# Ordering waits around the source-index shift in the adjacency build and the per-step scale update in the two-layer graph network kernel

A Trainium2 kernel in raw Bass, reviewed for correctness before it was run.

## The reference

~~~python
import numpy as np
import jax
import jax.numpy as jnp
def _softmax(x, axis=-1):
    return jax.nn.softmax(x, axis=axis)
def _gelu(x):
    return jax.nn.gelu(x, approximate=True)
def _silu(x):
    return jax.nn.silu(x)
def _sigmoid(x):
    return jax.nn.sigmoid(x)
def _layernorm(x, axis=-1, eps=1e-05):
    m = jnp.mean(x, axis=axis, keepdims=True)
    v = jnp.var(x, axis=axis, keepdims=True)
    return (x - m) / jnp.sqrt(v + eps)
def _scatter_add(tgt, idx, src, axis=0):
    return tgt.at[idx].add(src)
def _segment_sum(src, seg, n):
    return jax.ops.segment_sum(src, seg, n)
kernel_name = 'mk_gnn_preln_d2_gnn_r32_c5fe02'
def setup_inputs(seed: int=0):
    np.random.seed(seed)
    _w = jnp.asarray
    def _rec_inputs():
        import jax
        import jax.numpy as jnp
        _gk = jax.random.key(seed)
        x = -0.0003713 + 1 * jax.random.normal(jax.random.fold_in(_gk, 1), (3125, 128), jnp.float32)
        src = jax.random.randint(jax.random.fold_in(_gk, 2), (50000,), 0, 3125, jnp.int32)
        dst = jnp.minimum((3125 * jax.random.uniform(jax.random.fold_in(_gk, 3), (50000,)) ** 2.0).astype(jnp.int32), 99999)
        _o = jnp.argsort(dst, stable=True)
        src = src[_o]
        dst = dst[_o]
        return (x, src, dst)
    x, src, dst = _rec_inputs()
    def _L0_gnn_setup():
        import jax, jax.numpy as jnp
        import numpy as np
        N_NODES = 3125
        N_EDGES = 20000
        IN_FEATS = 128
        OUT_FEATS = 128
        key = jax.random.key(seed)
        k1, k2, k3, k4, k5 = jax.random.split(key, 5)
        feature = jax.random.normal(k1, (N_NODES, IN_FEATS), dtype=jnp.float32)
        src = jax.random.randint(k2, (N_EDGES,), 0, N_NODES, dtype=jnp.int64)
        dst = jax.random.randint(k3, (N_EDGES,), 0, N_NODES, dtype=jnp.int64)
        bound = 1.0 / np.sqrt(IN_FEATS)
        W = jax.random.uniform(k4, (OUT_FEATS, IN_FEATS), minval=-bound, maxval=bound, dtype=jnp.float32)
        b = jax.random.uniform(k5, (OUT_FEATS,), minval=-bound, maxval=bound, dtype=jnp.float32)
        return {'feature': feature, 'src': src, 'dst': dst, 'W': W, 'b': b}
    _L0_gnn_all = _L0_gnn_setup()
    _L0_gnn_in = {k: v for k, v in _L0_gnn_all.items() if k in ('W', 'b')}
    del _L0_gnn_all
    def _L1_gnn_setup():
        import jax, jax.numpy as jnp
        import numpy as np
        N_NODES = 50000
        N_EDGES = 25000
        IN_DIM = 128
        HID = 128
        TIME = 6.0
        STEPS = 12
        key = jax.random.key(seed)
        ks = jax.random.split(key, 8)
        gat_out = jax.random.normal(ks[0], (N_NODES, IN_DIM), dtype=jnp.float32)
        edge_index = jax.random.randint(ks[1], (2, N_EDGES), 0, N_NODES, dtype=jnp.int64)
        W_in = jax.random.normal(ks[2], (IN_DIM, HID), dtype=jnp.float32) * (1.0 / np.sqrt(IN_DIM))
        b_in = jnp.zeros((HID,), dtype=jnp.float32)
        W1 = jax.random.normal(ks[3], (HID, 2 * HID), dtype=jnp.float32) * (1.0 / np.sqrt(HID))
        b1 = jnp.zeros((2 * HID,), dtype=jnp.float32)
        W2 = jax.random.normal(ks[4], (2 * HID, HID), dtype=jnp.float32) * (1.0 / np.sqrt(2 * HID))
        b2 = jnp.zeros((HID,), dtype=jnp.float32)
        clearance = jnp.full((1,), 0.1, dtype=jnp.float32)
        return {'gat_out': gat_out, 'edge_index': edge_index, 'W_in': W_in, 'b_in': b_in, 'W1': W1, 'b1': b1, 'W2': W2, 'b2': b2, 'clearance': clearance}
    _L1_gnn_all = _L1_gnn_setup()
    _L1_gnn_in = {k: v for k, v in _L1_gnn_all.items() if k in ('W_in', 'b_in', 'W1', 'b1', 'W2', 'b2', 'clearance')}
    del _L1_gnn_all
    return {'x': x, 'src': src, 'dst': dst, 'L0_gnn_W': _L0_gnn_in['W'], 'L0_gnn_b': _L0_gnn_in['b'], 'L1_gnn_W_in': _L1_gnn_in['W_in'], 'L1_gnn_b_in': _L1_gnn_in['b_in'], 'L1_gnn_W1': _L1_gnn_in['W1'], 'L1_gnn_b1': _L1_gnn_in['b1'], 'L1_gnn_W2': _L1_gnn_in['W2'], 'L1_gnn_b2': _L1_gnn_in['b2'], 'L1_gnn_clearance': _L1_gnn_in['clearance']}
def reference(x, src, dst, L0_gnn_W, L0_gnn_b, L1_gnn_W_in, L1_gnn_b_in, L1_gnn_W1, L1_gnn_b1, L1_gnn_W2, L1_gnn_b2, L1_gnn_clearance):
    import jax
    import jax.numpy as jnp
    def _L0_gnn_ref(feature, src, dst, W, b):
        import jax, jax.numpy as jnp
        import numpy as np
        N_NODES = 3125
        N_EDGES = 20000
        IN_FEATS = 128
        OUT_FEATS = 128
        msgs = feature[src]
        h = jax.ops.segment_sum(msgs, dst, num_segments=N_NODES)
        return h @ W.T + b
    def _L1_gnn_ref(gat_out, edge_index, W_in, b_in, W1, b1, W2, b2, clearance):
        import jax, jax.numpy as jnp
        import numpy as np
        N_NODES = 50000
        N_EDGES = 25000
        IN_DIM = 128
        HID = 128
        TIME = 6.0
        STEPS = 12
        N = gat_out.shape[0]
        dt = TIME / STEPS
        src, dst = (edge_index[0], edge_index[1])
        h = jnp.tanh(gat_out @ W_in + b_in)
        deg = jax.ops.segment_sum(jnp.ones((src.shape[0],), dtype=h.dtype), dst, num_segments=N)
        deg = jnp.clip(deg, 1.0, None)[:, None]
        decay = jax.nn.relu(clearance)
        def step(h, _):
            agg = jax.ops.segment_sum(h[src], dst, num_segments=N) / deg
            diff = jnp.tanh(jax.nn.gelu(agg @ W1 + b1, approximate=False) @ W2 + b2)
            h = h + (diff - decay * h) * dt
            return (h, None)
        h, _ = jax.lax.scan(step, h, None, length=STEPS)
        return h
    edge_index = jnp.stack([src, dst])
    h = jnp.maximum(_layernorm(x, axis=-1), 0.0)
    x = x + _L0_gnn_ref(h, src, dst, L0_gnn_W, L0_gnn_b)
    h = jnp.maximum(_layernorm(x, axis=-1), 0.0)
    x = x + _L1_gnn_ref(h, edge_index, L1_gnn_W_in, L1_gnn_b_in, L1_gnn_W1, L1_gnn_b1, L1_gnn_W2, L1_gnn_b2, L1_gnn_clearance)
    return x
_drawn_inputs = setup_inputs
def setup_inputs(seed=0):
    import zlib
    import numpy as np
    out = dict(_drawn_inputs(seed))
    spreads = {'L1_gnn_b_in': (0.0, 0.1), 'L1_gnn_b1': (0.0, 0.1), 'L1_gnn_b2': (0.0, 0.1)}
    factors = {'L0_gnn_b': 6.317}
    for name, (base, spread) in spreads.items():
        noise = np.random.default_rng([zlib.crc32(name.encode()), seed]).standard_normal(out[name].shape)
        drawn = base * np.exp(spread * noise) if base else spread * noise
        out[name] = jnp.asarray(drawn.astype(out[name].dtype))
    for name, factor in factors.items():
        out[name] = (out[name] * factor).astype(out[name].dtype)
    return out
~~~

## The kernel before

This version failed with a data race:

~~~text
RaceCondition: Single-core race (core 0)
WRITE(state) without proper synchronization with prior op READ(state) which is DVE instruction #806, but this WRITE is only synchronized with DVE instructions through #804.
Prior Instruction I-192 : DVE TensorScalarPtr out=[dt.float16@state_set:R[DVE_tmp_190][[6400, 128], [1, 128]]] in=[dt.float16@state_set+3384:[[6400, 128], [1, 128]], dt.float32@state_set:R[DVE_tmp_195][[3200, 128], [1, 1]]] op0=AluOpType.is_equal reverse0=False op1=AluOpType.bypass reverse1=False apply_transpose=False is_tensor_scalar_addr=False is_scalar_tensor_tensor=False is_tensor_tensor_scan=False negate_second_output=False  update:S[s_oh]++1
Current Instruction I-199 : DVE TensorScalarPtr out=[dt.float32@state_set:[[3200, 128], [1, 391]]] in=[dt.float32@state_set:[[3200, 128], [1, 391]], -128] op0=AluOpType.add reverse0=False op1=AluOpType.bypass reverse1=False apply_transpose=False is_tensor_scalar_addr=False is_scalar_tensor_tensor=False is_tensor_tensor_scan=False negate_second_output=False  update:S[s_rel]++1
~~~

~~~python
from contextlib import ExitStack
import concourse.bass as bass
from concourse import mybir
ALU = mybir.AluOpType
ACT = mybir.ActivationFunctionType
AX = mybir.AxisListType
F32 = mybir.dt.float32
F16 = mybir.dt.float16
I32 = mybir.dt.int32
P = 128
STEPS = 12
DT = 6.0 / STEPS
EPS = 1e-5
LN_SCALE = 2.0 ** 11
CH = 512
ds = bass.ds
class Chain:
    def __init__(self, eng, sem, base=0):
        self.eng, self.sem, self.base, self.n = eng, sem, base, 0
    def __call__(self, ins):
        ins.then_inc(self.sem, 1)
        self.n += 1
        self.eng.wait_ge(self.sem, self.base + self.n)
def graph_layers_kernel(nc, x, src, dst, W0, b0, W_in, b_in, W1, b1, W2, b2, clearance, out):
    N, D = x.shape
    E = src.shape[0]
    HID = W1.shape[1]
    KT = -(-N // P)
    LASTK = N - (KT - 1) * P
    NF = N // CH
    TAIL = N - NF * CH
    TPC = CH // P
    EC = -(-E // P)
    ELAST = E - (P - 1) * EC
    NCH = NF + 1
    PW = KT * 2 * D
    assert D == P and HID == 2 * D and NF * TPC == KT - 1 and 0 < ELAST <= EC and TAIL == LASTK
    rdeg_dram = nc.dram_tensor("rdeg_scratch", [NCH, P, CH], F32, kind="Internal").ap()
    x1_dram = nc.dram_tensor("x1_scratch", [N, D], F32, kind="Internal").ap()
    def node_rows(dram, j):
        if isinstance(j, int) and j == NF:
            return dram[NF * CH:N, :]
        return dram[ds(j * CH, CH), :].rearrange("(a p) d -> p a d", p=P)
    with ExitStack() as ctx:
        def sb(name, shape, dt=F32):
            return ctx.enter_context(nc.sbuf_tensor(name, shape, dt))
        def sem(name):
            return ctx.enter_context(nc.semaphore(name))
        adj = sb("adj", [P, KT * N], F16)
        parts = sb("parts", [P, 2 * PW], F16)
        state = sb("state", [P, KT * P])
        rdeg = sb("rdeg", [P, CH])
        rdeg_tail = sb("rdeg_tail", [P, TAIL])
        agg = sb("agg", [P, CH])
        agg_tail = sb("agg_tail", [P, TAIL])
        hidden = sb("hidden", [P, 2, CH])
        erf = sb("erf", [P, CH])
        diff = sb("diff", [P, CH])
        w1 = sb("w1", [P, HID])
        w2 = sb("w2", [P, 2, D])
        w_in = sb("w_in", [P, D])
        w0t = sb("w0t", [P, D])
        b0_row = sb("b0_row", [P, D])
        ident = sb("ident", [P, P])
        b1_col = sb("b1_col", [P, 2])
        b1_erf = sb("b1_erf", [P, 2])
        b2_col = sb("b2_col", [P, 1])
        b_in_col = sb("b_in_col", [P, 1])
        decay = sb("decay", [P, 2])
        bound = sb("bound", [P, STEPS + 1])
        scale = sb("scale", [P, STEPS + 1])
        unscale = sb("unscale", [P, STEPS + 1])
        step_scale = sb("step_scale", [P, 2])
        stat = sb("stat", [P, 8, TPC])
        NPAD = N + N % 2
        onehot_dst = parts[:, 0:2 * NPAD]
        iota_dst = parts[:, 2 * NPAD:2 * NPAD + N]
        src_f = state[:, 0:EC]
        dst_f = state[:, EC:2 * EC]
        src_i = state[:, 2 * EC:3 * EC].bitcast(I32)
        dst_i = state[:, 3 * EC:4 * EC].bitcast(I32)
        onehot_src = state[:, 4 * EC:4 * EC + 128].bitcast(F16)
        iota_src = state[:, 4 * EC + 128:4 * EC + 192].bitcast(F16)
        ps = [ctx.enter_context(nc.psum_tensor(f"bank{i}", [P, CH], F32)) for i in range(8)]
        s_edges, s_w = sem("s_edges"), sem("s_w")
        s_fill, s_iota, s_const = sem("s_fill"), sem("s_iota"), sem("s_const")
        s_edge_f, s_cd = sem("s_edge_f"), sem("s_cd")
        s_w0t, s_id = sem("s_w0t"), sem("s_id")
        with nc.Block() as block:
            @block.sync
            def _(sp):
                sp.wait_ge(s_fill, 2)
                for dram, tile in ((src, src_i), (dst, dst_i)):
                    sp.dma_start(tile[0:P - 1, :], dram[0:(P - 1) * EC].rearrange("(p c) -> p c", c=EC)).then_inc(s_edges, 16)
                    sp.dma_start(tile[P - 1:P, 0:ELAST], dram[(P - 1) * EC:E].rearrange("(p c) -> p c", p=1)).then_inc(s_edges, 16)
                sp.dma_start(agg[:, 0:D], W0).then_inc(s_w, 16)
                sp.dma_start(w_in[:, :], W_in).then_inc(s_w, 16)
                sp.dma_start(w1[:, :], W1).then_inc(s_w, 16)
                sp.dma_start(w2[:, :, :], W2.rearrange("(h p) n -> p h n", p=P)).then_inc(s_w, 16)
                sp.dma_start(b0_row[:, :], b0.rearrange("(a n) -> a n", a=1).broadcast_to([P, D])).then_inc(s_w, 16)
                with nc.allow_non_contiguous_dma("bias columns"):
                    sp.dma_start(b1_col[:, :], b1.rearrange("(h p) -> p h", p=P)).then_inc(s_w, 16)
                    sp.dma_start(b2_col[:, :], b2.rearrange("(p a) -> p a", a=1)).then_inc(s_w, 16)
                    sp.dma_start(b_in_col[:, :], b_in.rearrange("(p a) -> p a", a=1)).then_inc(s_w, 16)
                    sp.dma_start(decay[:, 0:1], clearance.rearrange("(a n) -> a n", a=1).broadcast_to([P, 1])).then_inc(s_w, 16)
            @block.gpsimd
            def _(pool):
                pool.memset(src_i, -1).then_inc(s_fill, 1)
                pool.memset(dst_i, -1).then_inc(s_fill, 1)
                pool.iota(iota_dst, [[1, N]], base=-(N // 2), channel_multiplier=0,
                          allow_small_or_imprecise_dtypes=True).then_inc(s_iota, 1)
                pool.iota(iota_src, [[1, P]], base=0, channel_multiplier=0,
                          allow_small_or_imprecise_dtypes=True).then_inc(s_iota, 1)
                pool.memset(ident[:, :], 0.0).then_inc(s_id, 1)
                pool.wait_ge(s_id, 1)
                pool.affine_select(out=ident[:, :], in_=ident[:, :], compare_op=ALU.not_equal, fill=1.0, base=0,
                                   pattern=[[-1, P]], channel_multiplier=1).then_inc(s_const, 1)
            @block.vector
            def _(dve):
                link = Chain(dve, s_cd)
                dve.wait_ge(s_edges, 64)
                nc.vector.tensor_copy(src_f, src_i)
                nc.vector.tensor_copy(dst_f, dst_i).then_inc(s_edge_f, 1)
                dve.wait_ge(s_edge_f, 1)
                nc.vector.tensor_scalar(dst_f, dst_f, float(-(N // 2)), None, ALU.add).then_inc(s_edge_f, 1)
                dve.wait_ge(s_w, 9 * 16)
                nc.vector.tensor_scalar(b1_erf[:, :], b1_col[:, :], 0.5 ** 0.5, None, ALU.mult)
                nc.vector.tensor_scalar(w2[:, :, :], w2[:, :, :], 0.5, None, ALU.mult)
                link(nc.vector.tensor_scalar(decay[:, 1:2], decay[:, 0:1], 0.0, -1.0, ALU.max, ALU.mult))
                link(nc.vector.tensor_scalar(stat[:, 0, 0:1], decay[:, 1:2], DT, 1.0, ALU.mult, ALU.add))
                link(nc.vector.tensor_scalar(stat[:, 0, 1:2], stat[:, 0, 0:1], -1.0, None, ALU.mult))
                link(nc.vector.tensor_tensor(stat[:, 0, 0:1], stat[:, 0, 0:1], stat[:, 0, 1:2], ALU.max))
                link(nc.vector.memset(bound[:, 0:1], 1.0))
                for t in range(STEPS):
                    link(nc.vector.tensor_scalar(bound[:, t + 1:t + 2], bound[:, t:t + 1], stat[:, 0, 0:1], DT,
                                                 ALU.mult, ALU.add))
                link(nc.vector.tensor_scalar(unscale[:, :].bitcast(I32), bound[:, :].bitcast(I32), 0x7F800000, None,
                                             ALU.bitwise_and))
                link(nc.vector.tensor_scalar(unscale[:, :], unscale[:, :], 2.0 ** -14, None, ALU.mult))
                link(nc.vector.reciprocal(scale[:, :], unscale[:, :]))
                dve.wait_ge(s_w0t, 1)
                nc.vector.tensor_copy(w0t[:, :], ps[0][:, 0:D])
            @block.tensor
            def _(pe):
                pe.wait_ge(s_w, 9 * 16)
                pe.wait_ge(s_const, 1)
                nc.tensor.transpose(ps[0][:, 0:D], agg[:, 0:D], ident[:, :]).then_inc(s_w0t, 1)
        s_oh, s_ohused, s_full, s_evac, s_rel = (sem("s_oh"), sem("s_ohused"), sem("s_full"), sem("s_evac"),
                                                 sem("s_rel"))
        BPE = 7
        with nc.Block() as block:
            @block.vector
            def _(dve):
                with dve.Fori(0, KT) as k:
                    with dve.Fori(0, EC) as c:
                        n = k * EC + c
                        dve.wait_ge(s_ohused, n + 1)
                        nc.vector.tensor_scalar(onehot_dst[:, ds((n % 2) * NPAD, N)], iota_dst,
                                                dst_f[:, ds(c, 1)], None, ALU.is_equal)
                        nc.vector.tensor_scalar(onehot_src[:, ds((n % 2) * P, P)], iota_src, src_f[:, ds(c, 1)],
                                                None, ALU.is_equal).then_inc(s_oh, 1)
                    nc.vector.tensor_scalar(src_f, src_f, float(-P), None, ALU.add).then_inc(s_rel, 1)
                    dve.wait_ge(s_rel, k + 1)
                    dve.wait_ge(s_full, k + 1)
                    for i in range(BPE):
                        w = min(CH, N - CH * i)
                        last = nc.vector.tensor_copy(adj[:, ds(k * N + CH * i, w)], ps[i][:, 0:w])
                    last.then_inc(s_evac, 1)
            @block.tensor
            def _(pe):
                pe.sem_inc(s_ohused, 2)
                def products(k, c, start, stop):
                    n = k * EC + c
                    pe.wait_ge(s_oh, n + 1)
                    for i in range(BPE):
                        w = min(CH, N - CH * i)
                        last = nc.tensor.matmul(ps[i][:, 0:w], onehot_src[:, ds((n % 2) * P, P)],
                                                onehot_dst[:, ds((n % 2) * NPAD + CH * i, w)], start=start, stop=stop)
                    last.then_inc(s_ohused, 1)
                    return last
                with pe.Fori(0, KT) as k:
                    pe.wait_ge(s_evac, k)
                    products(k, 0, True, False)
                    with pe.Fori(1, EC - 1) as c:
                        products(k, c, False, False)
                    products(k, EC - 1, False, True)
        s_deg, s_degread, s_rdeg, s_rdegout, s_cr = (sem("s_deg"), sem("s_degread"), sem("s_rdeg"), sem("s_rdegout"),
                                                     sem("s_cr"))
        s_ones = sem("s_ones")
        ones = onehot_dst[:, 0:P]
        def width(j):
            return TAIL if isinstance(j, int) and j == NF else CH
        with nc.Block() as block:
            @block.vector
            def _(dve):
                nc.vector.memset(ones, 1.0).then_inc(s_ones, 1)
                for j in range(NCH):
                    w = width(j)
                    dve.wait_ge(s_deg, j + 1)
                    if j >= 1:
                        dve.wait_ge(s_rdegout, 16 * j)
                    nc.vector.tensor_scalar(erf[:, 0:w], ps[j % 2][:, 0:w], 1.0, None, ALU.max).then_inc(s_degread, 1)
                    dve.wait_ge(s_degread, j + 1)
                    if j == NF:
                        nc.vector.reciprocal(rdeg_tail[:, :], erf[:, 0:w])
                    else:
                        nc.vector.reciprocal(rdeg[:, :], erf[:, 0:w]).then_inc(s_rdeg, 1)
            @block.tensor
            def _(pe):
                pe.wait_ge(s_ones, 1)
                for j in range(NCH):
                    w = width(j)
                    if j >= 2:
                        pe.wait_ge(s_degread, j - 1)
                    for k in range(KT):
                        last = nc.tensor.matmul(ps[j % 2][:, 0:w], ones, adj[:, k * N + j * CH:k * N + j * CH + w],
                                                start=(k == 0), stop=(k == KT - 1))
                    last.then_inc(s_deg, 1)
            @block.sync
            def _(sp):
                for j in range(NF):
                    sp.wait_ge(s_rdeg, j + 1)
                    sp.dma_start(rdeg_dram[j], rdeg[:, :]).then_inc(s_rdegout, 16)
                sp.wait_ge(s_rdegout, 16 * NF)
        def layernorm(nc, link, sqrt_ready, root_ready, act_n, eng, xt, xc, sq, a, p):
            sums, mean, var, root, inv, tmp = (stat[0:p, i, 0:a] for i in range(6))
            def over_d(t):
                return t.rearrange("p (a o) -> p a o", o=1).broadcast_to([p, a, D])
            link(nc.vector.tensor_reduce(sums, xt, AX.X, ALU.add))
            link(nc.vector.tensor_scalar(mean, sums, 1.0 / D, None, ALU.mult))
            link(nc.vector.tensor_tensor(xc, xt, over_d(mean), ALU.subtract))
            link(nc.vector.tensor_tensor(sq, xc, xc, ALU.mult))
            link(nc.vector.tensor_reduce(sums, sq, AX.X, ALU.add))
            nc.vector.tensor_scalar(var, sums, 1.0 / D, EPS, ALU.mult, ALU.add).then_inc(sqrt_ready, 1)
            eng.wait_ge(sqrt_ready, act_n)
            eng.wait_ge(root_ready, act_n)
            link(nc.vector.reciprocal(inv, root))
            link(nc.vector.tensor_tensor(tmp, var, inv, ALU.mult))
            link(nc.vector.tensor_tensor(root, root, tmp, ALU.add))
            link(nc.vector.tensor_scalar(root, root, 0.5, None, ALU.mult))
            link(nc.vector.reciprocal(inv, root))
            link(nc.vector.tensor_tensor(xc, xc, over_d(inv), ALU.mult))
        def parity(t):
            if isinstance(t, int):
                return t % 2
            assert t.out_of_modulus % 2 == 0
            return t.guaranteed_mod_val % 2
        def part(t, k, h):
            return ds(parity(t) * PW + k * 2 * D + h * D, D)
        def parts4(t, j, h, a, p):
            v = parts[0:p, ds(parity(t) * PW + j * TPC * 2 * D, a * 2 * D)].rearrange("p (a h d) -> p a h d", a=a, h=2)
            return v[:, :, h, :]
        def tiled(t, a, p):
            return t[0:p, 0:a * D].rearrange("p (a d) -> p a d", a=a)
        s_xin, s_xused, s_var, s_root, s_cl = sem("s_xin"), sem("s_xused"), sem("s_var"), sem("s_root"), sem("s_cl")
        s_hi0 = sem("s_hi0")
        s_zero = sem("s_zero")
        x_buf = hidden[:, 0, :]
        xc_buf = hidden[:, 1, :]
        sq_buf = erf
        with nc.Block() as block:
            @block.sync
            def _(sp):
                for j in range(NCH):
                    a, p = (1, TAIL) if j == NF else (TPC, P)
                    if j >= 1:
                        sp.wait_ge(s_xused, j)
                    sp.dma_start(tiled(x_buf, a, p) if j < NF else x_buf[0:p, 0:D], node_rows(x, j)).then_inc(s_xin, 16)
            @block.scalar
            def _(act):
                for j in range(NCH):
                    a, p = (1, TAIL) if j == NF else (TPC, P)
                    act.wait_ge(s_var, j + 1)
                    nc.scalar.activation(stat[0:p, 3, 0:a], stat[0:p, 2, 0:a], ACT.Sqrt).then_inc(s_root, 1)
            @block.vector
            def _(dve):
                link = Chain(dve, s_cl)
                link(nc.vector.memset(parts[:, :], 0.0))
                link(nc.vector.memset(state[:, N:KT * P], 0.0))
                for j in range(NCH):
                    a, p = (1, TAIL) if j == NF else (TPC, P)
                    dve.wait_ge(s_xin, 16 * (j + 1))
                    layernorm(nc, link, s_var, s_root, j + 1, dve, tiled(x_buf, a, p), tiled(xc_buf, a, p),
                              tiled(sq_buf, a, p), a, p)
                    link(nc.vector.tensor_scalar(tiled(sq_buf, a, p), tiled(xc_buf, a, p), 0.0, LN_SCALE, ALU.max, ALU.mult))
                    link(nc.vector.tensor_copy(parts4(1, j, 0, a, p), tiled(sq_buf, a, p)))
                    ins = nc.vector.tensor_tensor(parts4(1, j, 1, a, p), tiled(sq_buf, a, p), parts4(1, j, 0, a, p),
                                                  ALU.subtract)
                    link.n += 0
                    ins.then_inc(s_xused, 1)
                    dve.wait_ge(s_xused, j + 1)
        def aggregate(eng, bank, t, j, wait_parts=None, between=None):
            w = width(j)
            for k in range(KT):
                if wait_parts is not None:
                    wait_parts(k)
                for h in range(2):
                    last = nc.tensor.matmul(bank[:, 0:w], parts[:, part(t, k, h)], adj[:, ds(j * CH + k * N, w)],
                                            start=(k == 0 and h == 0), stop=(k == KT - 1 and h == 1))
                if between is not None:
                    between(k)
            return last
        s_g, s_sum, s_y, s_yread, s_b0 = sem("s_g"), sem("s_sum"), sem("s_y"), sem("s_yread"), sem("s_b0")
        s_xin1, s_x1out, s_var1, s_root1, s_cf = (sem("s_xin1"), sem("s_x1out"), sem("s_var1"), sem("s_root1"),
                                                  sem("s_cf"))
        s_x1, s_ln, s_lnt, s_lntc, s_in, s_st, s_stt, s_hi, s_lo = (
            sem("s_x1"), sem("s_ln"), sem("s_lnt"), sem("s_lntc"), sem("s_in"), sem("s_st"), sem("s_stt"),
            sem("s_hi"), sem("s_lo"))
        x1_buf = diff
        with nc.Block() as block:
            @block.sync
            def _(sp):
                for j in range(NCH):
                    a, p = (1, TAIL) if j == NF else (TPC, P)
                    if j >= 1:
                        sp.wait_ge(s_x1, j)
                    sp.dma_start(tiled(x_buf, a, p) if j < NF else x_buf[0:p, 0:D], node_rows(x, j)).then_inc(s_xin1, 16)
                    sp.wait_ge(s_x1, j + 1)
                    sp.dma_start(node_rows(x1_dram, j), tiled(x1_buf, a, p) if j < NF else x1_buf[0:p, 0:D])\
                        .then_inc(s_x1out, 16)
                sp.wait_ge(s_x1out, 16 * NCH)
            @block.tensor
            def _(pe):
                for j in range(NCH):
                    w = width(j)
                    a, p = (1, TAIL) if j == NF else (TPC, P)
                    if j >= 2:
                        pe.wait_ge(s_sum, j - 1)
                    aggregate(pe, ps[j % 2], 1, j).then_inc(s_g, 1)
                    pe.wait_ge(s_sum, j + 1)
                    for i in range(a):
                        last = nc.tensor.matmul(ps[2][0:p, i * D:(i + 1) * D], agg[:, i * P:i * P + p], w0t[:, :],
                                                start=True, stop=True)
                    last.then_inc(s_y, 1)
                    pe.wait_ge(s_ln, j + 1)
                    for i in range(a):
                        last = nc.tensor.transpose(ps[3][:, i * P:i * P + p], xc_buf[0:p, i * D:(i + 1) * D],
                                                   ident[0:p, 0:p])
                    last.then_inc(s_lnt, 1)
                    pe.wait_ge(s_lntc, j + 1)
                    nc.tensor.matmul(ps[4][:, 0:w], w_in[:, :], agg[:, 0:w], start=True, stop=True).then_inc(s_in, 1)
                    pe.wait_ge(s_st, j + 1)
                    for i in range(a):
                        last = nc.tensor.transpose(ps[5][:, i * D:(i + 1) * D],
                                                   state[:, j * CH + i * P:j * CH + (i + 1) * P], ident[:, :])
                    last.then_inc(s_stt, 1)
            @block.scalar
            def _(act):
                for j in range(NCH):
                    w = width(j)
                    a, p = (1, TAIL) if j == NF else (TPC, P)
                    act.wait_ge(s_var1, j + 1)
                    nc.scalar.activation(stat[0:p, 3, 0:a], stat[0:p, 2, 0:a], ACT.Sqrt).then_inc(s_root1, 1)
                    act.wait_ge(s_lnt, j + 1)
                    nc.scalar.activation(agg[:, 0:w], ps[3][:, 0:w], ACT.Copy).then_inc(s_lntc, 1)
                    act.wait_ge(s_in, j + 1)
                    nc.scalar.activation(state[:, j * CH:j * CH + w], ps[4][:, 0:w], ACT.Tanh,
                                         bias=b_in_col[:, :]).then_inc(s_st, 1)
                    act.wait_ge(s_stt, j + 1)
                    nc.scalar.activation(parts4(0, j, 0, a, p), tiled(ps[5], a, p), ACT.Copy,
                                         scale=scale[0:p, 0:1]).then_inc(s_hi, 1)
            @block.vector
            def _(dve):
                link = Chain(dve, s_cf)
                for j in range(NCH):
                    w = width(j)
                    a, p = (1, TAIL) if j == NF else (TPC, P)
                    dve.wait_ge(s_g, j + 1)
                    nc.vector.tensor_scalar(agg[:, 0:w], ps[j % 2][:, 0:w], 1.0 / LN_SCALE, None, ALU.mult)\
                        .then_inc(s_sum, 1)
                    dve.wait_ge(s_y, j + 1)
                    dve.wait_ge(s_xin1, 16 * (j + 1))
                    if j >= 1:
                        dve.wait_ge(s_x1out, 16 * j)
                    link(nc.vector.tensor_tensor(tiled(x1_buf, a, p), tiled(ps[2], a, p), tiled(x_buf, a, p), ALU.add))
                    nc.vector.tensor_tensor(
                        tiled(x1_buf, a, p), tiled(x1_buf, a, p),
                        b0_row[0:p, :].rearrange("p (o d) -> p o d", o=1).broadcast_to([p, a, D]), ALU.add)\
                        .then_inc(s_x1, 1)
                    dve.wait_ge(s_x1, j + 1)
                    layernorm(nc, link, s_var1, s_root1, j + 1, dve, tiled(x1_buf, a, p), tiled(xc_buf, a, p),
                              tiled(sq_buf, a, p), a, p)
                    nc.vector.tensor_scalar(tiled(xc_buf, a, p), tiled(xc_buf, a, p), 0.0, None, ALU.max)\
                        .then_inc(s_ln, 1)
                    dve.wait_ge(s_hi, j + 1)
                    nc.vector.scalar_tensor_tensor(parts4(0, j, 1, a, p), tiled(ps[5], a, p), scale[0:p, 0:1],
                                                   parts4(0, j, 0, a, p), ALU.mult, ALU.subtract).then_inc(s_lo, 1)
        (t_parts, t_agg, t_aggs, t_hid, t_erf, t_lin, t_gelu, t_out, t_tanh, t_state, t_tr, t_hi, t_rdeg, t_cs,
         t_x1, t_fin, t_store, t_scale) = (
            sem("t_parts"), sem("t_agg"), sem("t_aggs"), sem("t_hid"), sem("t_erf"), sem("t_lin"), sem("t_gelu"),
            sem("t_out"), sem("t_tanh"), sem("t_state"), sem("t_tr"), sem("t_hi"), sem("t_rdeg"), sem("t_cs"),
            sem("t_x1"), sem("t_fin"), sem("t_store"), sem("t_scale"))
        HIDB, OUTB, TRB = (ps[3], ps[4]), ps[5], ps[6]
        LAST = STEPS - 1
        def agg_bank(j):
            return ps[2] if isinstance(j, int) and j == NF else ps[j % 2]
        def shape_of(j):
            return (1, TAIL) if j == NF else (TPC, P)
        def state_cols(j, i=0, n=None):
            return state[:, ds(j * CH + i * P, width(j) if n is None else n)]
        with nc.Block() as block:
            @block.sync
            def _(sp):
                def step(t):
                    for j in range(NF):
                        m = t * NF + j
                        if j >= 1:
                            sp.wait_ge(t_aggs, t * NCH + j)
                        elif not isinstance(t, int):
                            sp.wait_ge(t_aggs, t * NCH - 1)
                        sp.dma_start(rdeg[:, :], rdeg_dram[j]).then_inc(t_rdeg, 16)
                step(0)
                with sp.Fori(1, STEPS) as t:
                    step(t)
                for j in range(NCH):
                    a, p = shape_of(j)
                    n = LAST * NCH + j
                    if j == 0:
                        sp.wait_ge(t_gelu, 2 * STEPS * NCH)
                    else:
                        sp.wait_ge(t_fin, j)
                    sp.dma_start(tiled(erf, a, p) if j < NF else erf[0:p, 0:D], node_rows(x1_dram, j)).then_inc(t_x1, 16)
                    sp.wait_ge(t_fin, j + 1)
                    sp.dma_start(node_rows(out, j), tiled(rdeg, a, p) if j < NF else rdeg[0:p, 0:D]).then_inc(t_store, 16)
                sp.wait_ge(t_store, 16 * NCH)
            @block.tensor
            def _(pe):
                def chunk_sum(t, j, wait_parts=None, between=None):
                    n = t * NCH + j
                    if not (isinstance(n, int) and n < 2):
                        pe.wait_ge(t_aggs, n - 1)
                    aggregate(pe, agg_bank(j), t, j, wait_parts, between).then_inc(t_agg, 1)
                def project_up(t, j):
                    n = t * NCH + j
                    w = width(j)
                    pe.wait_ge(t_aggs, n + 1)
                    src_t = agg_tail if j == NF else agg
                    for half in range(2):
                        pe.wait_ge(t_lin, 2 * n)
                        nc.tensor.matmul(HIDB[half][:, 0:w], w1[:, half * P:(half + 1) * P], src_t[:, 0:w],
                                         start=True, stop=True).then_inc(t_hid, 1)
                def project_down(t, j):
                    n = t * NCH + j
                    w = width(j)
                    pe.wait_ge(t_tanh, n)
                    for half in range(2):
                        pe.wait_ge(t_gelu, 2 * n + 1 + half)
                        last = nc.tensor.matmul(OUTB[:, 0:w], w2[:, half, :], hidden[:, half, 0:w],
                                                start=(half == 0), stop=(half == 1))
                    last.then_inc(t_out, 1)
                def to_nodes(t, j, final=False):
                    n = t * NCH + j
                    a, p = shape_of(j)
                    pe.wait_ge(t_state, n + 1)
                    if final:
                        if j >= 1:
                            pe.wait_ge(t_fin, j)
                        else:
                            pe.wait_ge(t_parts, LAST * NCH)
                    else:
                        pe.wait_ge(t_parts, n)
                    for i in range(a):
                        last = nc.tensor.transpose(TRB[:, i * D:(i + 1) * D], state_cols(j, i, P), ident[:, :])
                    last.then_inc(t_tr, 1)
                def middle(t, final=False):
                    for j in range(1, NCH):
                        def between(k, j=j):
                            if k == 3:
                                project_up(t, j - 1)
                            if k == 11:
                                project_down(t, j - 1)
                            if k == 19 and not final:
                                to_nodes(t, j - 1)
                        chunk_sum(t, j, between=between if j < NF else None)
                def bridge(t):
                    def wait_parts(k):
                        if k == 0:
                            pe.wait_ge(t_parts, t * NCH + NF - 1)
                        if k == (NF - 1) * TPC:
                            pe.wait_ge(t_parts, t * NCH + NF)
                        if k == NF * TPC:
                            pe.wait_ge(t_parts, (t + 1) * NCH)
                    def between(k):
                        if k == 1:
                            project_up(t, NF - 1)
                        if k == 6:
                            project_down(t, NF - 1)
                        if k == 7:
                            project_up(t, NF)
                        if k == 10:
                            to_nodes(t, NF - 1)
                        if k == 15:
                            project_down(t, NF)
                        if k == 19:
                            to_nodes(t, NF)
                    chunk_sum(t + 1, 0, wait_parts, between)
                chunk_sum(0, 0)
                with pe.Fori(0, (LAST - 1) // 2) as pair:
                    for t in (pair * 2, pair * 2 + 1):
                        middle(t)
                        bridge(t)
                middle(LAST - 1)
                bridge(LAST - 1)
                middle(LAST, True)
                for j in (NF - 1, NF):
                    project_up(LAST, j)
                    project_down(LAST, j)
                for j in range(NCH):
                    to_nodes(LAST, j, True)
            @block.scalar
            def _(act):
                def dense(t, j, final=False):
                    n = t * NCH + j
                    w = width(j)
                    for half in range(2):
                        act.wait_ge(t_hid, 2 * n + 1 + half)
                        act.wait_ge(t_gelu, 2 * n + half)
                        nc.scalar.activation(erf[:, 0:w], HIDB[half][:, 0:w], ACT.Erf, bias=b1_erf[:, half:half + 1],
                                             scale=0.5 ** 0.5).then_inc(t_erf, 1)
                        act.wait_ge(t_out, n)
                        nc.scalar.activation(hidden[:, half, 0:w], HIDB[half][:, 0:w], ACT.Identity,
                                             bias=b1_col[:, half:half + 1]).then_inc(t_lin, 1)
                    act.wait_ge(t_out, n + 1)
                    act.wait_ge(t_state, n)
                    nc.scalar.activation(diff[:, 0:w], OUTB[:, 0:w], ACT.Tanh, bias=b2_col[:, :]).then_inc(t_tanh, 1)
                    if not final:
                        a, p = shape_of(j)
                        act.wait_ge(t_tr, n + 1)
                        nc.scalar.activation(parts4(t + 1, j, 0, a, p), tiled(TRB, a, p), ACT.Copy,
                                             scale=step_scale[0:p, 1:2]).then_inc(t_hi, 1)
                with act.Fori(0, (LAST - 1) // 2) as pair:
                    for t in (pair * 2, pair * 2 + 1):
                        for j in range(NCH):
                            dense(t, j)
                for j in range(NCH):
                    dense(LAST - 1, j)
                for j in range(NCH):
                    dense(LAST, j, True)
            @block.vector
            def _(dve):
                def scale_out(t, j):
                    n = t * NCH + j
                    w = width(j)
                    dve.wait_ge(t_agg, n + 1)
                    if j < NF:
                        dve.wait_ge(t_rdeg, 16 * (t * NF + j + 1))
                    dve.wait_ge(t_hid, 2 * (n - NF) if j == NF else 2 * n)
                    dst_t, r = (agg_tail, rdeg_tail) if j == NF else (agg, rdeg)
                    nc.vector.scalar_tensor_tensor(dst_t[:, 0:w], agg_bank(j)[:, 0:w], step_scale[:, 0:1], r[:, 0:w],
                                                   ALU.mult, ALU.mult).then_inc(t_aggs, 1)
                def dense(t, j, final):
                    n = t * NCH + j
                    w = width(j)
                    for half in range(2):
                        dve.wait_ge(t_erf, 2 * n + 1 + half)
                        dve.wait_ge(t_lin, 2 * n + 1 + half)
                        nc.vector.scalar_tensor_tensor(hidden[:, half, 0:w], erf[:, 0:w], 1.0, hidden[:, half, 0:w],
                                                       ALU.add, ALU.mult).then_inc(t_gelu, 1)
                    dve.wait_ge(t_tanh, n + 1)
                    nc.vector.scalar_tensor_tensor(diff[:, 0:w], state_cols(j), decay[:, 1:2], diff[:, 0:w],
                                                   ALU.mult, ALU.add).then_inc(t_cs, 1)
                    dve.wait_ge(t_cs, n + 1)
                    nc.vector.scalar_tensor_tensor(state_cols(j), diff[:, 0:w], DT, state_cols(j),
                                                   ALU.mult, ALU.add).then_inc(t_state, 1)
                    a, p = shape_of(j)
                    if not final:
                        dve.wait_ge(t_hi, n + 1)
                        nc.vector.scalar_tensor_tensor(parts4(t + 1, j, 1, a, p), tiled(TRB, a, p),
                                                       step_scale[0:p, 1:2], parts4(t + 1, j, 0, a, p),
                                                       ALU.mult, ALU.subtract).then_inc(t_parts, 1)
                def finish(t, j):
                    a, p = shape_of(j)
                    dve.wait_ge(t_tr, t * NCH + j + 1)
                    dve.wait_ge(t_x1, 16 * (j + 1))
                    if j >= 1:
                        dve.wait_ge(t_store, 16 * j)
                    nc.vector.tensor_tensor(tiled(rdeg, a, p), tiled(erf, a, p), tiled(TRB, a, p), ALU.add)\
                        .then_inc(t_fin, 1)
                def step(t, final=False):
                    nc.vector.tensor_copy(step_scale[:, 0:1], unscale[:, ds(t, 1)])
                    nc.vector.tensor_copy(step_scale[:, 1:2], scale[:, ds(t + 1, 1)]).then_inc(t_scale, 1)
                    dve.wait_ge(t_scale, t + 1)
                    scale_out(t, 0)
                    for j in range(1, NF):
                        dense(t, j - 1, final)
                        scale_out(t, j)
                    scale_out(t, NF)
                    dense(t, NF - 1, final)
                    dense(t, NF, final)
                with dve.Fori(0, (LAST - 1) // 2) as pair:
                    step(pair * 2)
                    step(pair * 2 + 1)
                step(LAST - 1)
                step(LAST, True)
                for j in range(NCH):
                    finish(LAST, j)
_INS = ['x', 'src', 'dst', 'L0_gnn_W', 'L0_gnn_b', 'L1_gnn_W_in', 'L1_gnn_b_in', 'L1_gnn_W1', 'L1_gnn_b1', 'L1_gnn_W2',
        'L1_gnn_b2', 'L1_gnn_clearance']
def kernel(**inputs):
    import numpy as _np
    import concourse.bacc as _bacc
    from concourse import mybir as _mybir
    from concourse.bass_utils import run_bass_kernel_spmd as _run
    nc = _bacc.Bacc("TRN2", target_bir_lowering=False, num_devices=1)
    arrays, args = {}, []
    for name in _INS:
        a = _np.ascontiguousarray(inputs[name])
        arrays[f"in_{name}"] = a
        args.append(nc.dram_tensor(f"in_{name}", a.shape, _mybir.dt.from_np(a.dtype), kind="ExternalInput").ap())
    shape = inputs['x'].shape
    args.append(nc.dram_tensor("out_0", shape, _mybir.dt.float32, kind="ExternalOutput").ap())
    graph_layers_kernel(nc, *args)
    r = _run(nc, [arrays], core_ids=[0])
    return r.results[0]["out_0"]
~~~

## The change

The kernel builds a dense fp16 adjacency count matrix from one-hot products, then runs a graph convolution and twelve diffusion steps on it with hand-placed semaphores. The change makes VectorE wait for its own last one-hot of a source tile before it shifts `src_f` in place by -128, which closes the reported write-after-read. It also makes each step wait for all earlier readers of `step_scale` before the two scale columns are replaced.

~~~diff
--- before.py
+++ after.py
@@ -158,8 +158,9 @@
                         nc.vector.tensor_scalar(onehot_dst[:, ds((n % 2) * NPAD, N)], iota_dst,
                                                 dst_f[:, ds(c, 1)], None, ALU.is_equal)
                         nc.vector.tensor_scalar(onehot_src[:, ds((n % 2) * P, P)], iota_src, src_f[:, ds(c, 1)],
                                                 None, ALU.is_equal).then_inc(s_oh, 1)
+                    dve.wait_ge(s_oh, (k + 1) * EC)
                     nc.vector.tensor_scalar(src_f, src_f, float(-P), None, ALU.add).then_inc(s_rel, 1)
                     dve.wait_ge(s_rel, k + 1)
                     dve.wait_ge(s_full, k + 1)
                     for i in range(BPE):
@@ -576,8 +577,10 @@
                         dve.wait_ge(t_store, 16 * j)
                     nc.vector.tensor_tensor(tiled(rdeg, a, p), tiled(erf, a, p), tiled(TRB, a, p), ALU.add)\
                         .then_inc(t_fin, 1)
                 def step(t, final=False):
+                    dve.wait_ge(t_aggs, t * NCH)
+                    dve.wait_ge(t_parts, t * NCH)
                     nc.vector.tensor_copy(step_scale[:, 0:1], unscale[:, ds(t, 1)])
                     nc.vector.tensor_copy(step_scale[:, 1:2], scale[:, ds(t + 1, 1)]).then_inc(t_scale, 1)
                     dve.wait_ge(t_scale, t + 1)
                     scale_out(t, 0)
~~~

## The check

The check is the build for the chip, then a run in the instruction-level simulator with its race detector on. The run must end, and the outputs must be finite and agree with the reference within bounds. The ways it can end:

A. it passes
B. a data race: two accesses to the same memory (SBUF, PSUM or DRAM) that nothing orders, a PSUM bank conflict among them
C. a semaphore race: a wait that different increments can meet, or an increment or clear that is not ordered with a wait and can change what the wait sees
D. deadlock or hang: instructions wait on each other for ever, whether the build finds the cycle, the simulator stops, or the run times out
E. NaN or inf turns up in an output or on the way
F. wrong values: finite, but they differ from the reference by more than the check allows
G. a read of memory that was never written or still holds another tile's data, or an access out of bounds
H. the build refuses the kernel: no space, an operand or instruction that the hardware rules do not allow, or a check of the builder such as low-precision accumulation
I. the chip stops the program with an error

## The review, before the run

Sizes: N=3125, E=50000, P=128. So KT=25, EC=391, NF=6, TAIL=53, NCH=7, BPE=7.

**The reported race.** `src_f` is read by the `onehot_src` instruction, which increments `s_oh` once per edge column. After trip k the count is (k+1)·391. The new `dve.wait_ge(s_oh, (k + 1) * EC)` therefore covers the last reader, which was instruction #806 in the report. The shifted value is ordered before the next trip's reads by `dve.wait_ge(s_rel, k + 1)`. Closed.

**One-hot double buffer.** `pe.sem_inc(s_ohused, 2)` seeds the count. DVE at n waits for n+1, which means products up to n-2 are done. The slot n%2 is then free. PE waits for `s_oh` ≥ n+1 before reading. Closed.

**PSUM banks 0 to 6 in the adjacency build.** PE writes them and DVE copies them to `adj`. DVE guards the copy with `dve.wait_ge(s_full, k + 1)`, and PE guards reuse with `pe.wait_ge(s_evac, k)`. The increments have to be counted:
- `s_evac` is incremented by the last of the seven copies, which come after the `s_full` wait.
- `s_full` is created by `sem("s_full")` and waited on by DVE. No line increments it. `products` attaches only `last.then_inc(s_ohused, 1)` and returns `last`. The call `products(k, EC - 1, False, True)` discards that return value.

Trip 0 with numbers: PE finishes 391 products and `s_ohused` reaches 393. PE then enters k=1 and waits for `s_evac` ≥ 1. DVE has `s_oh`=391, shifts `src_f`, sees `s_rel`=1, and waits for `s_full` ≥ 1 while it stays 0. The copies behind that wait never issue, so `s_evac` stays 0. SP, ACT and Pool have no work in this block that could help. Both engines wait for ever.

The previous version stopped at the `src_f` shift, one instruction before this wait, so its report could not show the missing increment. Between that point and the stall, only the shift and PE's last products run, and both are ordered as above.

**`step_scale` reuse.** Column 0 is read by `scale_out`, which increments `t_aggs`. Column 1 is read by ScalarE (`t_hi`) and then by the DVE low-part instruction, which waits for `t_hi` and increments `t_parts`. Both counts are t·7 after t steps. At t=11 the wait is 77, and steps 0 to 10 supply 77 even though the final step adds no `t_parts`. The waits are sound and reachable, but the run does not get that far.

**Padding and range.** Padded edges hold -1. For dst this becomes -1563, below the iota minimum of -1562. For src, -1 only decreases under the shifts. Neither matches. Centred indices fit fp16 exactly.

**Space.** `adj` takes 156,250 bytes, `parts` 25,600 and `state` 12,800. The total is near 212,000 bytes per partition, just under the usable 208 KiB in the Trainium skill's SBUF page. The earlier version already built with the same tensors.

**Block edges.** `s_iota` is never waited on, but the block boundary orders `iota_dst` and `iota_src` before the one-hots. The earlier run passed through those reads without a report.

**Numerics.** Counts in fp16 and the high/low split look adequate, though nothing after the adjacency build is reached.

Least trusted place: the `s_full` handshake at the end of each source tile.

Chances: A 1%, B 2%, C 1%, D 94%, E 0.3%, F 0.7%, G 0.3%, H 0.5%, I 0.2%.

Forecast: D

## The result

The version deadlocked.

~~~text
DeadlockException: Deadlock detected!
simulate(): machine quiescent with 5 timeline(s) still parked — deadlock:
  core 0 I-471: parked on SemWait { wait: SyncWait { sync_type: semaphore, id: 97, ant_name: Some("barrier_Pool_Activation_PE_DVE_SP_release"), wait_mode: sem_ge_imm, wait_value: Some(1), wait_reg: None }, receive_overhead_ns: 4 }
  core 0 I-477: parked on SemWait { wait: SyncWait { sync_type: semaphore, id: 97, ant_name: Some("barrier_Pool_Activation_PE_DVE_SP_release"), wait_mode: sem_ge_imm, wait_value: Some(1), wait_reg: None }, receive_overhead_ns: 0 }
  core 0 I-479: parked on SemWait { wait: SyncWait { sync_type: semaphore, id: 96, ant_name: Some("barrier_Pool_Activation_PE_DVE_SP_gather"), wait_mode: sem_ge_imm, wait_value: Some(4), wait_reg: None }, receive_overhead_ns: 8 }
  core 0 I-5151: parked on SemWait { wait: SyncWait { sync_type: semaphore, id: 111, ant_name: Some("s_full"), wait_mode: sem_ge_reg, wait_value: None, wait_reg: Some("DVE_tmp_199") }, receive_overhead_ns: 11 }
  core 0 I-5158: parked on SemWait { wait: SyncWait { sync_type: semaphore, id: 112, ant_name: Some("s_evac"), wait_mode: sem_ge_reg, wait_value: None, wait_reg: Some("PE_PE___fori_261_i_snap_264") }, receive_overhead_ns: 12 }
  The program has branches, so an instruction said to be still to come may never run.
  Core 0: DVE is stuck at I-5151 (FusedRegOps, just before kernel.py:168): s_full (Sem111) is 0 and must be >= 1. Nothing found on this core adds to it.
  Core 0: PE is stuck at I-5158 (FusedRegOps, just before kernel.py:178): s_evac (Sem112) is 0 and must be >= 1. DVE I-249 (TensorCopy, kernel.py:168) would add 1, but comes 13 instructions after I-5151, where DVE is stuck.
  Core 0: SP is stuck at I-477 (EventSemaphore, just before kernel.py:224): barrier_Pool_Activation_PE_DVE_SP_release (Sem97) is 0 and must be >= 1. PL I-480 (EventSemaphore) would add 4, but comes 1 instruction after I-479, where PL is stuck; 4 more instructions would add to it.
  Core 0: PL is stuck at I-479 (EventSemaphore): barrier_Pool_Activation_PE_DVE_SP_gather (Sem96) is 2 and must be >= 4. ACT I-720 (Drain, just before kernel.py:275) would add 1, but comes 1 instruction after I-471, where ACT is stuck; 17 more instructions would add to it.
  Core 0: ACT is stuck at I-471 (EventSemaphore): barrier_Pool_Activation_PE_DVE_SP_release (Sem97) is 0 and must be >= 1. PL I-480 (EventSemaphore) would add 4, but comes 1 instruction after I-479, where PL is stuck; 4 more instructions would add to it.
~~~

## The repair

A later version passed the same check. Against the failing version:

~~~diff
--- before.py
+++ after.py
@@ -162,7 +162,7 @@
                     dve.wait_ge(s_oh, (k + 1) * EC)
                     nc.vector.tensor_scalar(src_f, src_f, float(-P), None, ALU.add).then_inc(s_rel, 1)
                     dve.wait_ge(s_rel, k + 1)
-                    dve.wait_ge(s_full, k + 1)
+                    dve.wait_ge(s_ohused, 2 + (k + 1) * EC)
                     for i in range(BPE):
                         w = min(CH, N - CH * i)
                         last = nc.vector.tensor_copy(adj[:, ds(k * N + CH * i, w)], ps[i][:, 0:w])
~~~

## Why

The fault is a semaphore that is waited on and never incremented. The line `s_oh, s_ohused, s_full, s_evac, s_rel = (...)` creates `s_full`, and VectorE waits on it with `dve.wait_ge(s_full, k + 1)`. No `then_inc` or `sem_inc` in the kernel names it. `products` ends with `last.then_inc(s_ohused, 1)` and `return last`, and the caller `products(k, EC - 1, False, True)` drops the returned matmul.

In code order, VectorE comes first. Its trip runs 391 one-hot pairs, the new `s_oh` wait, the shift, the `s_rel` wait, the `s_full` wait, then seven copies, the last carrying `last.then_inc(s_evac, 1)`. TensorE is written below it. Its trip opens with `pe.wait_ge(s_evac, k)`, followed by 391 products.

- Trip k=0: TensorE's wait for `s_evac` ≥ 0 passes and the products run. The seed of 2 plus 391 increments brings `s_ohused` to 393.
- VectorE finishes its one-hots, passes the `s_oh` wait at 391, shifts `src_f`, and stops at `s_full` ≥ 1.
- TensorE reaches k=1 and stops at `s_evac` ≥ 1.

TensorE thus waits for VectorE's copy, and VectorE waits for an increment that does not exist. This is no cycle between two holders. It is one wait without a producer, with a second engine queued behind it.

The tool says the same: "s_full (Sem111) is 0 and must be >= 1. Nothing found on this core adds to it." For `s_evac` it names the TensorCopy "13 instructions after I-5151, where DVE is stuck". The three other parked timelines, SP, ACT and Pool, are at an all-engine barrier whose gather count is 2 and must be 4. That fits VectorE and TensorE being the two missing.

The change under review did not introduce the fault. The `s_full` wait was already in the previous version, whose run ended on the race at the `src_f` shift, which precedes that wait. The new `s_oh` wait let the run go past the shift, and the next obstacle appeared.

The repair is one line. `dve.wait_ge(s_ohused, 2 + (k + 1) * EC)` replaces the dead wait with a count that TensorE really produces. Every product adds 1 on its seventh matmul, so the value (393 for k=0) is reached only when all products of trip k are done. The Trainium skill's page "TensorE: Matmul & The Clock Gate" states that matmuls complete in program order, so that last increment covers all seven banks.

The count cannot be met early. TensorE's next products need `s_evac` ≥ k+1, which comes only after these copies. The line is therefore a true order between the last matmul and the copies out of PSUM, and it cures the fault. The repaired version passed the check.

`s_full` is left declared and unused, and the returned `last` is still discarded. Neither does harm. The `s_oh` wait and the two waits in `step` remain in the passing version and have nothing to do with the deadlock.

The evidence does not settle whether the two waits in `step` were needed: the failing run never reached them, and no run without them got that far. An alternative, incrementing `s_full` from the returned matmul, is not run. That matmul already carries an increment of `s_ohused`, and nothing shown says whether it may carry a second.

## On a chip

It would hang a chip too: VectorE would wait on `s_full` with no instruction to raise it, and TensorE would wait behind it on `s_evac`. This rests on the code and on the Trainium skill's page "Debugging Trainium Hangs", which lists an unsatisfiable semaphore wait among the causes of a kernel hang; no chip run is shown.

## The review in hindsight

The review was right, and the deciding step was to look for the producer of each semaphore as well as its wait: "`s_full` is created by `sem("s_full")` and waited on by DVE. No line increments it." It followed the return value of `products` to its discarded use, then walked trip 0 with numbers. Its predicted stall values, `s_full` at 0 against 1 and `s_evac` at 0 against 1, are those in the tool's message.

It also explained why the earlier report could not show the fault, since that run ended at the shift. One small slip stands there: the shift is not "one instruction before this wait", because `dve.wait_ge(s_rel, k + 1)` lies between. That wait is met by the shift's own increment, so the conclusion is unaffected. A second slip is calling #806 the last reader. VectorE issues 26 instructions before the one-hot pairs, so #804, #806 and #808 are the `onehot_src` instructions of columns 388, 389 and 390. #806 is the first unordered reader and #808 is the last. The new wait at 391 covers both.

Its judgement that the `step` waits are "sound and reachable" was not tested by the failing run. They are present in the version that passed.

## What to carry to other kernels

For every semaphore, list each line that adds to it beside each line that waits on it, and treat a wait for a count above zero with no producer as a hang. Check that an instruction a helper returns really receives its increment at the call site. When a change fixes the first reported fault, read on from that point, because the earlier run proved nothing about what follows it. Before an existing counter replaces a dead one, check that the right instruction increments it, that its target includes any seed, and that the target cannot be reached early.
